# A change to a kernel

A Trainium2 kernel in raw Bass. Each change is traced through the code before it is run; then its result is given, and at the end why.

## The kernel

This version passes the check below.

~~~python
import concourse.bass as bass
import concourse.mybir as mybir
from concourse.alu_op_type import AluOpType as ALU
from contextlib import ExitStack
F32 = mybir.dt.float32
I32 = mybir.dt.int32
BF16 = mybir.dt.bfloat16
FP16 = mybir.dt.float16
ACT = mybir.ActivationFunctionType
AX = mybir.AxisListType
FIELDS, EMB, DENSE, BATCH = 40, 32, 16, 2048
LN_EPS = 1e-3
SLOTS = 4
GROUPS = FIELDS // SLOTS
CB = 512
BT = CB // 128
CHUNKS = BATCH // CB
HID1, HID2 = 512, 256
M1, M2 = HID1 // 128, HID2 // 128
ROW = SLOTS * EMB
PICK_P = 128
PICKED = ((2, 3, 12, 17), (19, 24, 32, 33), (34, 35, 36, 37))
PG = len(PICKED)
GATHERED = (38, 39, 4, 5, 7, 8, 9, 10, 13, 15, 16, 18, 25, 26, 31, 0, 11, 20, 21, 23, 29, 1, 6, 14, 22, 27, 28, 30)
FIELD_AT = [f for g in PICKED for f in g] + list(GATHERED)
PICK_V = [[10 if f in (4, 5) else 8 for f in g] for g in PICKED]
V_AT = [[sum(v[:r]) for r in range(SLOTS)] for v in PICK_V]
V_SUM = [sum(v) for v in PICK_V]
STAGE_AT = [sum(V_SUM[:g]) * EMB for g in range(PG + 1)]
PARTS = 3
PAIRS = []
for _s in range(GROUPS):
    PAIRS += [("full", _s, _q) for _q in range(_s)]
    if _s % 2:
        PAIRS.append(("diag", _s - 1, _s))
NP = len(PAIRS)
NH = 2 * NP
FIRST = [min(n for n, p in enumerate(PAIRS) if s in p[1:]) for s in range(GROUPS)]
DIAG = (((0, 1), (0, 2), (1, 3)), ((3, 0), (2, 1), (2, 3)))
W_START = [SLOTS * EMB * sum(1 if p[0] == "full" else 2 for p in PAIRS[:n]) for n in range(NP + 1)]
W_COLS = W_START[-1]
W_CUTS = [0] + [W_START[FIRST[s]] for s in (2, 4, 6, 8)] + [W_COLS]
T_RING = 3
U_RING = 6
X_RING = 12
X_COLS = 16
HOT_LEAD = 2
HOT_RING = 4
STAGE_SLOT = 3
assert STAGE_AT[-1] <= (X_RING - STAGE_SLOT) * BT * ROW
COLS_AT = {2: 3, 5: 4, 8: 5, 10: 6, 19: 7, 25: 8, 31: 9}
PICK_AT = {11: (0, 0), 12: (0, 1), 13: (0, 2), 14: (0, 3), 26: (1, 0), 27: (1, 1), 29: (1, 2), 30: (1, 3),
           44: (2, 0), 45: (2, 1), 47: (2, 2), 48: (2, 3)}
PIECES = list(PICK_AT.values())
OWN_PICKS = {0: [(2, 0), (2, 1)], 1: [(2, 2), (2, 3)]}
OWN_HOTS = {(0, 0): [(2, 0)], (0, 1): [(2, 1)], (1, 0): [(2, 2)], (1, 1): [(2, 3)]}
DW_EARLY = 4 * 8
def piece_blocks(g, k):
    return [v for v in (2 * k, 2 * k + 1) if v < max(PICK_V[g])]
MLP_KINDS = [("rows", 0), ("turn", 0)] + [("layer1", m) for m in range(M1)] + [("layer2", m) for m in range(M2)] \
    + [("layer3", 0)]
MLP_STEPS = len(MLP_KINDS)
MLP_PLACES = ((2,), (15,), (16,), (17,), (18,), (19,), (20, 21, 22, 23), (36, 37, 38, 39), (41, 42))
MLP_NEEDS = {"turn": 0, "layer1": 1, "layer2": 1 + M1, "layer3": MLP_STEPS - 2}
LN_OPS, ROOT_OP = 10, 5
LN_AT = {3 + n + (1 if n > ROOT_OP else 0): n for n in range(LN_OPS)}
ROOT_AT = 3 + ROOT_OP + 1
def block_no(c, g, v):
    at = [(gg, vv) for gg, k in PIECES for vv in piece_blocks(gg, k)]
    return c * len(at) + at.index((g, v))
BLOCKS = sum(len(piece_blocks(*piece)) for piece in PIECES)
def by_vector(c, v):
    return c == 0 or v % 2 == 0
def hots_made(c, g, v, vector):
    n = block_no(c, g, v) + 1
    first = min(n, BLOCKS)
    rest = [by_vector(1, vv) for gg, k in PIECES for vv in piece_blocks(gg, k)]
    later = sum(rest[i % BLOCKS] == vector for i in range(max(n - BLOCKS, 0)))
    return (first if vector else 0) + later
def side_uses():
    out = [("pick", 0, 0), ("pick", 0, 1)]
    for c in range(CHUNKS):
        for p in range(NP):
            if c == 0 and p in OWN_PICKS:
                out += [("pick", 0, g) for g, k in OWN_PICKS[p] if k == 0]
            if c > 0:
                out += [("mlp", c - 1, n) for n, places in enumerate(MLP_PLACES) if places[0] == p]
            if p in COLS_AT:
                out.append(("cols", c, COLS_AT[p]))
            if c + 1 < CHUNKS and p in PICK_AT and PICK_AT[p][1] == 0:
                out.append(("pick", c + 1, PICK_AT[p][0]))
    return out
SIDE = side_uses()
def tower(nc, ids, pick_ids, wide_scratch, pick_tables, iota, dense_ctx, tables, w_pairs, dense_w, dense_b, gamma, beta, eye, group_sum,
          w1, b1, w2, b2, w3, out):
    ctx = ExitStack()
    with ctx:
        def sb(name, shape, dt=F32):
            return ctx.enter_context(nc.sbuf_tensor(name, shape, dt))
        def sem(name):
            return ctx.enter_context(nc.semaphore(name))
        index = sb("index", [128, CHUNKS * len(GATHERED) * BT], I32)
        x_rows = sb("x_rows", [128, X_RING, BT, ROW])
        x_cols = sb("x_cols", [128, X_COLS, CB])
        w_sb = sb("w_sb", [128, W_COLS])
        parts = [sb(f"parts{g}", [PICK_P, PARTS, V_SUM[g] * EMB], BF16) for g in range(PG)]
        wide = sb("wide", [PICK_P, 2, SLOTS, CB], FP16)
        hot = sb("hot", [PICK_P, HOT_RING, SLOTS, CB], BF16)
        iota_sb = sb("iota_sb", [PICK_P, 2, 18])
        dw = sb("dw", [128, NH * 2, DENSE])
        u = sb("u", [128, U_RING, 2, CB])
        ident = sb("ident", [128, 128])
        gsum = sb("gsum", [128, DENSE])
        ones = sb("ones", [1, 128])
        db_row = sb("db_row", [1, DENSE])
        gamma_b = sb("gamma_b", [128, DENSE])
        beta_b = sb("beta_b", [128, DENSE])
        w1_sb = sb("w1_sb", [2 * DENSE, HID1])
        w2_sb = sb("w2_sb", [128, M1, HID2])
        w3_sb = sb("w3_sb", [128, M2])
        b1_sb = sb("b1_sb", [128, M1])
        b2_sb = sb("b2_sb", [128, M2])
        h_sums = sb("h_sums", [128, CB])
        h_rows = sb("h_rows", [128, BT, DENSE])
        ln_sum = sb("ln_sum", [128, BT])
        ln_mean = sb("ln_mean", [128, BT])
        ln_cent = sb("ln_cent", [128, BT, DENSE])
        ln_sq = sb("ln_sq", [128, BT, DENSE])
        ln_var = sb("ln_var", [128, BT])
        ln_ve = sb("ln_ve", [128, BT])
        ln_root = sb("ln_root", [128, BT])
        ln_rstd = sb("ln_rstd", [128, BT])
        ln_z = sb("ln_z", [128, BT, DENSE])
        ln_g = sb("ln_g", [128, BT, DENSE])
        z_rows = sb("z_rows", [128, BT, 2 * DENSE])
        z_cols = sb("z_cols", [2 * DENSE, CB])
        hid1 = sb("hid1", [128, M1, CB])
        hid2 = sb("hid2", [128, M2, CB])
        y_row = sb("y_row", [1, CB])
        stage = x_rows[0:PICK_P, STAGE_SLOT:, :, :].rearrange("p a b n -> p (a b n)")
        tables_sb = [stage[:, STAGE_AT[g]:STAGE_AT[g + 1]] for g in range(PG)]
        t_ps = ctx.enter_context(nc.psum_tensor("t_ps", [128, T_RING, 2, CB], F32))
        side_ps = ctx.enter_context(nc.psum_tensor("side_ps", [128, CB], F32))
        h_ps = ctx.enter_context(nc.psum_tensor("h_ps", [128, CB], F32))
        def last_ps(n):
            return t_ps[:, n // 2 % T_RING, n % 2, :]
        index_in = [sem(f"index_in{i}") for i in range(2)]
        gathered = [[sem(f"gathered{i}_{s}") for s in range(PG, GROUPS)] for i in range(2)]
        ids_cast, iota_in = sem("ids_cast"), sem("iota_in")
        table_in = [sem(f"table_in{g}") for g in range(PG)]
        wide_in = [sem(f"wide_in{i}") for i in range(2)]
        part_high, part_rest, part_mid, part_low = sem("part_high"), sem("part_rest"), sem("part_mid"), sem("part_low")
        hot_dve, hot_square, hot_act, hot_used = sem("hot_dve"), sem("hot_square"), sem("hot_act"), sem("hot_used")
        pick_ok = sem("pick_ok")
        ident_in, dw_in, dw_late_in, small_in = sem("ident_in"), sem("dw_in"), sem("dw_late_in"), sem("small_in")
        w_in = [sem(f"w_in{i}") for i in range(len(W_CUTS) - 1)]
        dense_in, y_out = sem("dense_in"), sem("y_out")
        cols_tp, cols_ok = sem("cols_tp"), sem("cols_ok")
        t_ok, u_ok, summed = sem("t_ok"), sem("u_ok"), sem("summed")
        h_out, memset_ok = sem("h_out"), sem("memset_ok")
        mlp_mm, mlp_act, ln_op, root = sem("mlp_mm"), sem("mlp_act"), sem("ln_op"), sem("root")
        block = ctx.enter_context(nc.Block())
        small = [(gsum[:, :], group_sum), (db_row[:, :], dense_b), (gamma_b[:, :], gamma.to_broadcast([128, DENSE])),
                 (beta_b[:, :], beta.to_broadcast([128, DENSE])), (w1_sb[:, :], w1),
                 (w2_sb[:, :, :], w2.rearrange("(k p) n -> p k n", p=128)),
                 (w3_sb[:, :], w3), (b1_sb[:, :], b1), (b2_sb[:, :], b2)]
        def half_no(c, p, half):
            return c * NH + 2 * p + half + 1
        def pair_no(c, p):
            return c * NP + p + 1
        def group_no(c, s):
            return c * PG + s + 1 if s < PG else c * (GROUPS - PG) + s - PG + 1
        def group_ok(s):
            return pick_ok if s < PG else cols_ok
        def mlp_no(c, n):
            return c * MLP_STEPS + n + 1
        def half_of(g, half):
            cut = V_AT[g][2] * EMB
            return slice(half * cut, cut if half == 0 else V_SUM[g] * EMB)
        def x_of(c, s):
            return (c * GROUPS + s) % X_COLS
        def ring_of(c, s):
            return (group_no(c, s) - 1) % X_RING
        @block.gpsimd
        def _(pool):
            pool.dma_start(wide_scratch, pick_ids).then_inc(ids_cast, 16)
            for c in range(CHUNKS):
                for s in range(PG, GROUPS):
                    if (c, s) == (0, PG):
                        pool.wait_ge(index_in[0], 16)
                    if (c, s) == (0, PG + 2):
                        pool.wait_ge(index_in[1], 16)
                    if (c, s) == (0, PG + STAGE_SLOT):
                        pool.wait_ge(part_low, 2 * PG)
                    if group_no(c, s) > X_RING:
                        pool.wait_ge(cols_tp, group_no(c, s) - X_RING)
                    for r in range(SLOTS):
                        for bt in range(BT):
                            n = ((group_no(c, s) - 1) * SLOTS + r) * BT + bt
                            pool.indirect_dma_start(
                                x_rows[:, ring_of(c, s), bt, r * EMB:(r + 1) * EMB], None, tables[FIELD_AT[SLOTS * s + r]],
                                bass.IndirectOffsetOnAxis(ap=index[:, n:n + 1], axis=0),
                            ).then_inc(gathered[c % 2][s - PG], 16)
        @block.sync
        def _(sp):
            def load_wide(c, g):
                n = c * PG + g
                if n >= 2:
                    cc, gg = divmod(n - 2, PG)
                    last = max(PICK_V[gg]) - 1
                    sp.wait_ge(hot_dve, hots_made(cc, gg, last, True))
                    if cc > 0:
                        sp.wait_ge(hot_act, hots_made(cc, gg, last, False))
                sp.dma_start(wide[:, n % 2, :, :].rearrange("p r n -> p (r n)"),
                             wide_scratch[n:n + 1, :].to_broadcast([PICK_P, SLOTS * CB])).then_inc(wide_in[n % 2], 16)
            first = 2 * SLOTS * BT
            sp.dma_start(index[:, 0:first], ids[:, 0:first]).then_inc(index_in[0], 16)
            def load_table(g):
                sp.dma_start(tables_sb[g], pick_tables[:, STAGE_AT[g]:STAGE_AT[g + 1]]).then_inc(table_in[g], 16)
            def load_w(i):
                sp.dma_start(w_sb[:, W_CUTS[i]:W_CUTS[i + 1]], w_pairs[:, W_CUTS[i]:W_CUTS[i + 1]]).then_inc(w_in[i], 16)
            def load_dw(tiles, landed):
                for k in range(SLOTS):
                    src = dense_w[k:k + 1, tiles]
                    sp.dma_start(dw[k * EMB:(k + 1) * EMB, tiles, :],
                                 src.to_broadcast([EMB, src.shape[1], DENSE])).then_inc(landed, 16)
            load_table(0)
            sp.dma_start(iota_sb[:, :, :], iota).then_inc(iota_in, 16)
            sp.wait_ge(ids_cast, 16)
            load_wide(0, 0)
            load_table(1)
            load_wide(0, 1)
            load_w(0)
            load_dw(slice(0, DW_EARLY), dw_in)
            load_table(2)
            load_wide(0, 2)
            load_w(1)
            sp.dma_start(index[:, first:], ids[:, first:]).then_inc(index_in[1], 16)
            sp.dma_start(ident[:, :], eye).then_inc(ident_in, 16)
            load_w(2)
            load_dw(slice(DW_EARLY, None), dw_late_in)
            for i in range(3, len(W_CUTS) - 1):
                load_w(i)
            for dst, src in small:
                sp.dma_start(dst, src).then_inc(small_in, 16)
            for c in range(1, CHUNKS):
                for g in range(PG):
                    load_wide(c, g)
        @block.scalar
        def _(act):
            def cols_out(c, s):
                if s < PG:
                    act.wait_ge(hot_used, block_no(c, s, max(PICK_V[s]) - 1) + 1)
                else:
                    act.wait_ge(cols_tp, group_no(c, s))
                if c * GROUPS + s >= X_COLS:
                    act.wait_ge(u_ok, half_no((c * GROUPS + s - X_COLS) // GROUPS, NP - 1, 1))
                nc.scalar.activation(x_cols[:, x_of(c, s), :], side_ps[:, :], ACT.Copy).then_inc(group_ok(s), 1)
            def split_high(g, half):
                act.wait_ge(table_in[g], 16)
                nc.scalar.activation(parts[g][:, 0, half_of(g, half)], tables_sb[g][:, half_of(g, half)], ACT.Copy)\
                  .then_inc(part_high, 1)
            def split_mid(g, half):
                act.wait_ge(part_rest, 2 * g + half + 1)
                nc.scalar.activation(parts[g][:, 1, half_of(g, half)], tables_sb[g][:, half_of(g, half)], ACT.Copy)\
                  .then_inc(part_mid, 1)
            def hots(c, g, v):
                n = block_no(c, g, v)
                if v <= 1:
                    act.wait_ge(wide_in[(c * PG + g) % 2], 16 * ((c * PG + g) // 2 + 1))
                if n >= HOT_RING:
                    act.wait_ge(hot_used, n - HOT_RING + 1)
                for half in (0, 1):
                    if v >= PICK_V[g][2 * half]:
                        continue
                    column = v + (8 if PICK_V[g][2 * half] == 10 else 0)
                    op = nc.scalar.activation(hot[:, n % HOT_RING, 2 * half:2 * half + 2, :],
                                              wide[:, (c * PG + g) % 2, 2 * half:2 * half + 2, :], ACT.Square,
                                              bias=iota_sb[:, 1, column:column + 1])
                op.then_inc(hot_square, 1)
                act.wait_ge(hot_square, hots_made(c, g, v, False))
                used = slice(0 if v < PICK_V[g][0] else 2, SLOTS)
                nc.scalar.activation(hot[:, n % HOT_RING, used, :], hot[:, n % HOT_RING, used, :], ACT.Relu,
                                     bias=1.0, scale=-1.0).then_inc(hot_act, 1)
            def sums_out(c):
                act.wait_ge(summed, pair_no(c, NP - 1))
                if c >= 1:
                    act.wait_ge(mlp_mm, mlp_no(c - 1, 0))
                nc.scalar.activation(h_sums[:, :], h_ps[:, :], ACT.Copy).then_inc(h_out, 1)
            def load_dense(c):
                if c >= 1:
                    act.wait_ge(mlp_mm, mlp_no(c - 1, 1))
                act.dma_start(z_rows[:, :, DENSE:2 * DENSE], dense_ctx[c].rearrange("(b p) n -> p b n", p=128))\
                   .then_inc(dense_in, 16)
            def norm_root(c):
                act.wait_ge(ln_op, c * LN_OPS + ROOT_OP + 1)
                nc.scalar.activation(ln_root[:, :], ln_ve[:, :], ACT.Sqrt).then_inc(root, 1)
            def mlp_step(c, n, ps):
                kind, m = MLP_KINDS[n]
                act.wait_ge(mlp_mm, mlp_no(c, n))
                if kind == "rows":
                    op = nc.scalar.activation(h_rows[:, :, :], ps[:, 0:BT * DENSE]
                                              .rearrange("p (b d) -> p b d", d=DENSE), ACT.Copy)
                elif kind == "turn":
                    op = nc.scalar.activation(z_cols[:, :], ps[0:2 * DENSE, :], ACT.Copy)
                elif kind == "layer1":
                    op = nc.scalar.activation(hid1[:, m, :], ps, ACT.Relu, bias=b1_sb[:, m:m + 1])
                elif kind == "layer2":
                    op = nc.scalar.activation(hid2[:, m, :], ps, ACT.Relu, bias=b2_sb[:, m:m + 1])
                else:
                    if c >= 1:
                        act.wait_ge(y_out, 16 * c)
                    op = nc.scalar.activation(y_row[:, :], ps[0:1, :], ACT.Copy)
                op.then_inc(mlp_act, 1)
                if kind == "layer3":
                    act.wait_ge(mlp_act, mlp_no(c, n))
                    act.dma_start(out[c:c + 1, :], y_row[:, :]).then_inc(y_out, 16)
            act.wait_ge(iota_in, 16)
            for g in range(PG):
                for half in (0, 1):
                    split_high(g, half)
                for half in (0, 1):
                    split_mid(g, half)
                if g == 1:
                    cols_out(0, 0)
            cols_out(0, 1)
            for c in range(CHUNKS):
                for p in range(NP):
                    if c == 0 and p in OWN_PICKS:
                        for g, k in OWN_PICKS[p]:
                            if k == (max(PICK_V[g]) - 1) // 2:
                                cols_out(0, g)
                    if c > 0:
                        if p == 1:
                            act.wait_ge(small_in, 16 * len(small))
                            sums_out(c - 1)
                            load_dense(c - 1)
                        if p == ROOT_AT:
                            norm_root(c - 1)
                        for n, places in enumerate(MLP_PLACES):
                            if p == places[-1]:
                                mlp_step(c - 1, n, side_ps[:, :])
                    if p in COLS_AT:
                        cols_out(c, COLS_AT[p])
                    if c + 1 < CHUNKS:
                        if p in PICK_AT and PICK_AT[p] == (PICK_AT[p][0], (max(PICK_V[PICK_AT[p][0]]) - 1) // 2):
                            cols_out(c + 1, PICK_AT[p][0])
                        if p + HOT_LEAD in PICK_AT:
                            g, k = PICK_AT[p + HOT_LEAD]
                            for v in piece_blocks(g, k):
                                if not by_vector(c + 1, v):
                                    hots(c + 1, g, v)
            sums_out(CHUNKS - 1)
            load_dense(CHUNKS - 1)
            for n in range(MLP_STEPS):
                mlp_step(CHUNKS - 1, n, last_ps(n))
                if n == 0:
                    norm_root(CHUNKS - 1)
            act.wait_ge(y_out, 16 * CHUNKS)
        @block.vector
        def _(dve):
            def multiply(c, p, half):
                kind, a, b = PAIRS[p]
                n = half_no(c, p, half) - 1
                dve.wait_ge(t_ok, n + 1)
                if p == 0 or max(a, b) > max(PAIRS[p - 1][1:]):
                    dve.wait_ge(group_ok(max(a, b)), group_no(c, max(a, b)))
                if n >= U_RING:
                    dve.wait_ge(summed, (n - U_RING) // 2 + 1)
                g = x_of(c, b if kind == "full" or half else a)
                nc.vector.tensor_tensor(u[:, n % U_RING], t_ps[:, n % T_RING],
                                        x_cols[:, g:g + 1, :].to_broadcast([128, 2, CB]), ALU.mult).then_inc(u_ok, 1)
            def over_rows(ap):
                return ap.unsqueeze(1).to_broadcast([128, BT, DENSE])
            def over_dense(ap):
                return ap.unsqueeze(2).to_broadcast([128, BT, DENSE])
            def norm_op(c, n):
                if n == 0:
                    dve.wait_ge(mlp_act, mlp_no(c, 0))
                else:
                    dve.wait_ge(ln_op, c * LN_OPS + n)
                if n == 0:
                    op = nc.vector.tensor_reduce(ln_sum[:, :], h_rows[:, :, :], AX.X, ALU.add)
                elif n == 1:
                    op = nc.vector.tensor_scalar(ln_mean[:, :], ln_sum[:, :], 1.0 / DENSE, None, ALU.mult)
                elif n == 2:
                    op = nc.vector.tensor_tensor(ln_cent[:, :, :], h_rows[:, :, :], over_dense(ln_mean[:, :]), ALU.subtract)
                elif n == 3:
                    op = nc.vector.tensor_tensor(ln_sq[:, :, :], ln_cent[:, :, :], ln_cent[:, :, :], ALU.mult)
                elif n == 4:
                    op = nc.vector.tensor_reduce(ln_var[:, :], ln_sq[:, :, :], AX.X, ALU.add)
                elif n == 5:
                    op = nc.vector.tensor_scalar(ln_ve[:, :], ln_var[:, :], 1.0 / DENSE, LN_EPS, ALU.mult, ALU.add)
                elif n == 6:
                    dve.wait_ge(root, c + 1)
                    op = nc.vector.reciprocal(ln_rstd[:, :], ln_root[:, :])
                elif n == 7:
                    op = nc.vector.tensor_tensor(ln_z[:, :, :], ln_cent[:, :, :], over_dense(ln_rstd[:, :]), ALU.mult)
                elif n == 8:
                    op = nc.vector.tensor_tensor(ln_g[:, :, :], ln_z[:, :, :], over_rows(gamma_b[:, :]), ALU.mult)
                else:
                    op = nc.vector.tensor_tensor(z_rows[:, :, 0:DENSE], ln_g[:, :, :], over_rows(beta_b[:, :]), ALU.add)
                op.then_inc(ln_op, 1)
            def split_rest(g, half):
                dve.wait_ge(part_high, 2 * g + half + 1)
                nc.vector.tensor_tensor(tables_sb[g][:, half_of(g, half)], tables_sb[g][:, half_of(g, half)],
                                        parts[g][:, 0, half_of(g, half)], ALU.subtract).then_inc(part_rest, 1)
            def split_low(g, half):
                dve.wait_ge(part_mid, 2 * g + half + 1)
                nc.vector.tensor_tensor(parts[g][:, 2, half_of(g, half)], tables_sb[g][:, half_of(g, half)],
                                        parts[g][:, 1, half_of(g, half)], ALU.subtract).then_inc(part_low, 1)
            def hots(c, g, v):
                n = block_no(c, g, v)
                if v <= 1:
                    dve.wait_ge(wide_in[(c * PG + g) % 2], 16 * ((c * PG + g) // 2 + 1))
                if n >= HOT_RING:
                    dve.wait_ge(hot_used, n - HOT_RING + 1)
                if len(set(PICK_V[g])) == 1:
                    op = nc.vector.tensor_scalar(hot[:, n % HOT_RING, :, :], wide[:, (c * PG + g) % 2, :, :],
                                                 iota_sb[:, 0, v:v + 1], None, ALU.is_equal)
                else:
                    for half in (0, 1):
                        if v >= PICK_V[g][2 * half]:
                            continue
                        column = v + (8 if PICK_V[g][2 * half] == 10 else 0)
                        op = nc.vector.tensor_scalar(hot[:, n % HOT_RING, 2 * half:2 * half + 2, :],
                                                     wide[:, (c * PG + g) % 2, 2 * half:2 * half + 2, :],
                                                     iota_sb[:, 0, column:column + 1], None, ALU.is_equal)
                op.then_inc(hot_dve, 1)
            nc.vector.memset(h_ps[:, :], 0.0).then_inc(memset_ok, 1)
            nc.vector.memset(ones[:, :], 1.0).then_inc(memset_ok, 1)
            nc.vector.memset(ln_ve[:, :], 1.0).then_inc(memset_ok, 1)
            split_rest(0, 0)
            split_rest(0, 1)
            split_low(0, 0)
            split_low(0, 1)
            dve.wait_ge(iota_in, 16)
            for g in (0, 1):
                for v in range(max(PICK_V[g])):
                    hots(0, g, v)
                    if v in (2, 3, 4, 5):
                        (split_rest if v < 4 else split_low)(g + 1, v % 2)
            for c in range(CHUNKS):
                for p in range(NP):
                    for half in (0, 1):
                        multiply(c, p, half)
                        if c == 0:
                            for g, k in OWN_HOTS.get((p, half), []):
                                for v in piece_blocks(g, k):
                                    hots(0, g, v)
                    if c + 1 < CHUNKS and p + HOT_LEAD + 1 in PICK_AT:
                        g, k = PICK_AT[p + HOT_LEAD + 1]
                        for v in piece_blocks(g, k):
                            if by_vector(c + 1, v):
                                hots(c + 1, g, v)
                    if c > 0 and p in LN_AT:
                        if LN_AT[p] == 0:
                            dve.wait_ge(small_in, 16 * len(small))
                        norm_op(c - 1, LN_AT[p])
            for n in range(LN_OPS):
                norm_op(CHUNKS - 1, n)
        @block.tensor
        def _(pe):
            def side_free(use):
                at = SIDE.index(use)
                if at > 0:
                    kind, c, n = SIDE[at - 1]
                    if kind in ("cols", "pick"):
                        pe.wait_ge(group_ok(n), group_no(c, n))
                    else:
                        pe.wait_ge(mlp_act, mlp_no(c, n))
            def transpose_rows(c, s):
                side_free(("cols", c, s))
                pe.wait_ge(gathered[c % 2][s - PG], 16 * SLOTS * BT * (c // 2 + 1))
                for bt in range(BT):
                    last = nc.tensor.transpose(side_ps[:, bt * 128:(bt + 1) * 128], x_rows[:, ring_of(c, s), bt, :],
                                               ident[:, :])
                last.then_inc(cols_tp, 1)
            def pick(c, g, v):
                n = block_no(c, g, v)
                if by_vector(c, v):
                    pe.wait_ge(hot_dve, hots_made(c, g, v, True))
                else:
                    pe.wait_ge(hot_act, hots_made(c, g, v, False))
                for part in range(PARTS):
                    for r in range(SLOTS):
                        if v < PICK_V[g][r]:
                            at = (V_AT[g][r] + v) * EMB
                            last = nc.tensor.matmul(side_ps[r * EMB:(r + 1) * EMB, :], parts[g][:, part, at:at + EMB],
                                                    hot[:, n % HOT_RING, r, :], start=v == 0 and part == 0,
                                                    stop=v == PICK_V[g][r] - 1 and part == PARTS - 1)
                last.then_inc(hot_used, 1)
            def pick_piece(c, g, k):
                if k == 0:
                    side_free(("pick", c, g))
                for v in piece_blocks(g, k):
                    pick(c, g, v)
            def products(c, p, half):
                kind, a, b = PAIRS[p]
                n = half_no(c, p, half) - 1
                if n >= T_RING:
                    pe.wait_ge(u_ok, n - T_RING + 1)
                at = W_START[p]
                for i in range(2):
                    if kind == "full":
                        r = 2 * half + i
                        rows = slice(r * EMB, (r + 1) * EMB)
                        last = nc.tensor.matmul(t_ps[:, n % T_RING, i, :], w_sb[rows, at:at + ROW],
                                                x_cols[rows, x_of(c, a), :], start=True, stop=True)
                    else:
                        rows = slice(2 * i * EMB, 2 * (i + 1) * EMB)
                        w = at + half * ROW
                        last = nc.tensor.matmul(t_ps[:, n % T_RING, i, :], w_sb[rows, w:w + ROW],
                                                x_cols[rows, x_of(c, b if half else a), :], start=True, stop=True)
                last.then_inc(t_ok, 1)
            def sums(c, p):
                for half in (0, 1):
                    n = half_no(c, p, half) - 1
                    pe.wait_ge(u_ok, n + 1)
                    for i in range(2):
                        r = 2 * half + i
                        last = nc.tensor.matmul(h_ps[32 * r:32 * r + DENSE, :], dw[:, 4 * p + r, :],
                                                u[:, n % U_RING, i, :], start=p == 0, stop=p == NP - 1)
                last.then_inc(summed, 1)
            def mlp_step(c, n, ps, share=0, shares=1):
                kind, m = MLP_KINDS[n]
                if n >= 1 and share == 0:
                    pe.wait_ge(mlp_act, mlp_no(c, MLP_NEEDS[kind]))
                if kind == "rows":
                    pe.wait_ge(h_out, c + 1)
                    for bt in range(BT):
                        dst = ps[:, bt * DENSE:(bt + 1) * DENSE]
                        nc.tensor.matmul(dst, h_sums[:, bt * 128:(bt + 1) * 128], gsum[:, :], start=True, stop=False)
                        last = nc.tensor.matmul(dst, ones[:, :], db_row[:, :], start=False, stop=True)
                elif kind == "turn":
                    pe.wait_ge(ln_op, (c + 1) * LN_OPS)
                    pe.wait_ge(dense_in, 16 * (c + 1))
                    for bt in range(BT):
                        last = nc.tensor.transpose(ps[0:2 * DENSE, bt * 128:(bt + 1) * 128], z_rows[:, bt, :], ident[:, :])
                elif kind == "layer1":
                    last = nc.tensor.matmul(ps, w1_sb[:, m * 128:(m + 1) * 128], z_cols[:, :], start=True, stop=True)
                elif kind == "layer2":
                    for k in range(share * M1 // shares, (share + 1) * M1 // shares):
                        last = nc.tensor.matmul(ps, w2_sb[:, k, m * 128:(m + 1) * 128], hid1[:, k, :],
                                                start=k == 0, stop=k == M1 - 1)
                else:
                    for k in range(share * M2 // shares, (share + 1) * M2 // shares):
                        last = nc.tensor.matmul(ps[0:1, :], w3_sb[:, k:k + 1], hid2[:, k, :],
                                                start=k == 0, stop=k == M2 - 1)
                if share == shares - 1:
                    last.then_inc(mlp_mm, 1)
            for g in (0, 1):
                pe.wait_ge(part_low, 2 * (g + 1))
                for k in range(-(-max(PICK_V[g]) // 2)):
                    pick_piece(0, g, k)
            pe.wait_ge(memset_ok, 3)
            pe.wait_ge(pick_ok, group_no(0, 1))
            for c in range(CHUNKS):
                for p in range(NP):
                    if p == 0 or max(PAIRS[p][1:]) > max(PAIRS[p - 1][1:]):
                        pe.wait_ge(group_ok(max(PAIRS[p][1:])), group_no(c, max(PAIRS[p][1:])))
                    for i, at in enumerate(W_CUTS[:-1]):
                        if c == 0 and at == W_START[p]:
                            pe.wait_ge(w_in[i], 16)
                    products(c, p, 0)
                    products(c, p, 1)
                    if c > 0:
                        for n, places in enumerate(MLP_PLACES):
                            if p in places:
                                if p == places[0]:
                                    side_free(("mlp", c - 1, n))
                                mlp_step(c - 1, n, side_ps[:, :], places.index(p), len(places))
                    if c == 0 and p in OWN_PICKS:
                        for g, k in OWN_PICKS[p]:
                            if k == 0:
                                pe.wait_ge(part_low, 2 * (g + 1))
                            pick_piece(0, g, k)
                    if p in COLS_AT:
                        if (c, p) == (0, min(COLS_AT)):
                            pe.wait_ge(ident_in, 16)
                        transpose_rows(c, COLS_AT[p])
                    if c + 1 < CHUNKS and p in PICK_AT:
                        pick_piece(c + 1, *PICK_AT[p])
                    if p > 0:
                        if c == 0 and p == 1:
                            pe.wait_ge(dw_in, 16 * SLOTS)
                        if c == 0 and 4 * (p - 1) == DW_EARLY:
                            pe.wait_ge(dw_late_in, 16 * SLOTS)
                        if c > 0 and p == 1:
                            pe.wait_ge(h_out, c)
                        sums(c, p - 1)
                    elif c > 0:
                        sums(c - 1, NP - 1)
                        if c == 1:
                            pe.wait_ge(small_in, 16 * len(small))
            sums(CHUNKS - 1, NP - 1)
            for n in range(MLP_STEPS):
                mlp_step(CHUNKS - 1, n, last_ps(n))
def kernel(**inputs):
    import numpy as np
    import concourse.bacc as bacc
    from concourse.bass_utils import run_bass_kernel_spmd
    arr = {k: np.asarray(v) for k, v in inputs.items()}
    w_in, dense_in = arr["L0_rec_W"], arr["L0_rec_dense_w"]
    w_pairs = np.zeros((SLOTS, EMB, W_COLS), np.float32)
    dense_w = np.zeros((SLOTS, NH * 2, DENSE), np.float32)
    def place(at, tile, fi, fj, r, s):
        lo, hi = min(fi, fj), max(fi, fj)
        pair = lo * (FIELDS - 1) - lo * (lo - 1) // 2 + hi - lo - 1
        w_pairs[r, :, at + s * EMB:at + (s + 1) * EMB] = w_in[pair] if fi < fj else w_in[pair].T
        dense_w[s, tile] = dense_in[pair]
    for p, (kind, a, b) in enumerate(PAIRS):
        if kind == "full":
            for r in range(SLOTS):
                for s in range(SLOTS):
                    place(W_START[p], 4 * p + r, FIELD_AT[SLOTS * a + r], FIELD_AT[SLOTS * b + s], r, s)
        else:
            for half, g in enumerate((a, b)):
                for i in range(2):
                    for r, s in DIAG[i]:
                        place(W_START[p] + half * ROW, 4 * p + 2 * half + i, FIELD_AT[SLOTS * g + r],
                              FIELD_AT[SLOTS * g + s], r, s)
    ids = arr["ids"].reshape(CHUNKS, BT, 128, FIELDS)[:, :, :, list(GATHERED)]
    ids = ids.transpose(2, 0, 3, 1).reshape(128, CHUNKS * len(GATHERED) * BT)
    pick_tables = np.zeros((PICK_P, STAGE_AT[-1]), np.float32)
    for g, fields in enumerate(PICKED):
        for r, f in enumerate(fields):
            at, table = STAGE_AT[g] + V_AT[g][r] * EMB, arr[f"tbl_{f}"]
            padded = np.zeros((PICK_P * PICK_V[g][r], EMB), np.float32)
            padded[:len(table)] = table
            pick_tables[:, at:at + PICK_V[g][r] * EMB] = padded.reshape(PICK_P, -1)
    rows = np.concatenate([v * np.arange(PICK_P)[:, None] + np.arange(v)[None, :] for v in (8, 10)], axis=1)
    data = {
        "ids": ids,
        "pick_ids": arr["ids"][:, [f for g in PICKED for f in g]].reshape(CHUNKS, CB, PG, SLOTS).transpose(0, 2, 3, 1)
        .reshape(CHUNKS * PG, SLOTS * CB),
        "pick_tables": pick_tables,
        "iota": np.stack([rows, -rows], axis=1).astype(np.float32),
        "dense_ctx": arr["dense_ctx"].reshape(CHUNKS, CB, DENSE),
        **{f"tbl_{f}": arr[f"tbl_{f}"] for f in range(FIELDS)},
        "w_pairs": w_pairs.reshape(SLOTS * EMB, W_COLS),
        "dense_w": dense_w,
        "dense_b": arr["L0_rec_dense_b"].reshape(1, DENSE),
        "gamma": arr["L0_rec_gamma"].reshape(1, DENSE),
        "beta": arr["L0_rec_beta"].reshape(1, DENSE),
        "eye": np.eye(128, dtype=np.float32),
        "group_sum": np.tile(np.eye(32, DENSE, dtype=np.float32), (SLOTS, 1)),
        "w1": arr["W_top1"],
        "b1": np.ascontiguousarray(arr["b_top1"].reshape(M1, 128).T),
        "w2": arr["W_top2"],
        "b2": np.ascontiguousarray(arr["b_top2"].reshape(M2, 128).T),
        "w3": np.ascontiguousarray(arr["W_top3"].reshape(M2, 128).T),
    }
    nc = bacc.Bacc("TRN2", target_bir_lowering=False, num_devices=1)
    arrays, aps = {}, {}
    for name, a in data.items():
        arrays[f"in_{name}"] = np.ascontiguousarray(a)
        aps[name] = nc.dram_tensor(f"in_{name}", a.shape, mybir.dt.from_np(a.dtype), kind="ExternalInput").ap()
    out = nc.dram_tensor("out", (CHUNKS, CB), F32, kind="ExternalOutput").ap()
    wide_scratch = nc.dram_tensor("wide_scratch", (CHUNKS * PG, SLOTS * CB), FP16).ap()
    tower(nc, aps["ids"], aps["pick_ids"], wide_scratch, aps["pick_tables"], aps["iota"], aps["dense_ctx"], [aps[f"tbl_{f}"] for f in range(FIELDS)], aps["w_pairs"], aps["dense_w"],
          aps["dense_b"], aps["gamma"], aps["beta"], aps["eye"], aps["group_sum"], aps["w1"], aps["b1"], aps["w2"],
          aps["b2"], aps["w3"], out)
    r = run_bass_kernel_spmd(nc, [arrays], core_ids=[0])
    return r.results[0]["out"].reshape(BATCH, 1)
~~~

## The check

Each version is built for the chip and then run in the instruction-level simulator with its race detector on. The run must end, and the outputs must be finite and agree with the reference within bounds. A version can fail by a data race, a semaphore race, a deadlock, NaN or inf, wrong values, a read of memory that it has not written, or a refusal by the build. The simulator fills memory that was never written with NaN and refuses most reads of bytes that still belong to an earlier tile. The race detector takes semaphore waits and drains, with what follows from them, as order. Queue order serves between TensorE's matmuls and transposes, except in the row-tile case below; on another engine it does not order a compute instruction's write after an earlier compute instruction's read, whatever the distance. It also counts as data races, when nothing orders them, two engines on one PSUM bank and 32-partition quadrant, reads included; two matmuls from different row tiles of one tiling mode into one bank and quadrant; and two Pool instructions in which different Q7 cores both read or both write the same 16 partitions, the cores being counted from each operand's start partition. A wait on an engine's compute instruction covers its earlier compute instructions. Most reads of SBUF or PSUM bytes last written under another tensor's name are refused, padding included.

## Change 1, to the kernel above

~~~diff
--- before.py
+++ after.py
@@ -48,7 +48,8 @@
 HOT_RING = 4
 STAGE_SLOT = 3
 assert STAGE_AT[-1] <= (X_RING - STAGE_SLOT) * BT * ROW
-COLS_AT = {2: 3, 5: 4, 8: 5, 10: 6, 19: 7, 25: 8, 31: 9}
+TURNS = CB // 32
+COLS_AT = {FIRST[s] - 3: s for s in range(PG, GROUPS)}
 PICK_AT = {11: (0, 0), 12: (0, 1), 13: (0, 2), 14: (0, 3), 26: (1, 0), 27: (1, 1), 29: (1, 2), 30: (1, 3),
            44: (2, 0), 45: (2, 1), 47: (2, 2), 48: (2, 3)}
 PIECES = list(PICK_AT.values())
@@ -85,13 +86,11 @@
                 out += [("pick", 0, g) for g, k in OWN_PICKS[p] if k == 0]
             if c > 0:
                 out += [("mlp", c - 1, n) for n, places in enumerate(MLP_PLACES) if places[0] == p]
-            if p in COLS_AT:
-                out.append(("cols", c, COLS_AT[p]))
             if c + 1 < CHUNKS and p in PICK_AT and PICK_AT[p][1] == 0:
                 out.append(("pick", c + 1, PICK_AT[p][0]))
     return out
 SIDE = side_uses()
-def tower(nc, ids, pick_ids, wide_scratch, pick_tables, iota, dense_ctx, tables, w_pairs, dense_w, dense_b, gamma, beta, eye, group_sum,
+def tower(nc, ids, pick_ids, wide_scratch, pick_tables, iota, base_rows, dense_ctx, table, w_pairs, dense_w, dense_b, gamma, beta, eye, group_sum,
           w1, b1, w2, b2, w3, out):
     ctx = ExitStack()
     with ctx:
@@ -99,8 +98,9 @@
             return ctx.enter_context(nc.sbuf_tensor(name, shape, dt))
         def sem(name):
             return ctx.enter_context(nc.semaphore(name))
-        index = sb("index", [128, CHUNKS * len(GATHERED) * BT], I32)
-        x_rows = sb("x_rows", [128, X_RING, BT, ROW])
+        index = sb("index", [128, CHUNKS, GROUPS - PG, TURNS], I32)
+        base = sb("base", [128, GROUPS - PG], I32)
+        x_rows = sb("x_rows", [128, X_RING, TURNS, EMB])
         x_cols = sb("x_cols", [128, X_COLS, CB])
         w_sb = sb("w_sb", [128, W_COLS])
         parts = [sb(f"parts{g}", [PICK_P, PARTS, V_SUM[g] * EMB], BF16) for g in range(PG)]
@@ -155,7 +155,7 @@
         ident_in, dw_in, dw_late_in, small_in = sem("ident_in"), sem("dw_in"), sem("dw_late_in"), sem("small_in")
         w_in = [sem(f"w_in{i}") for i in range(len(W_CUTS) - 1)]
         dense_in, y_out = sem("dense_in"), sem("y_out")
-        cols_tp, cols_ok = sem("cols_tp"), sem("cols_ok")
+        index_ok, cols_ok = sem("index_ok"), sem("cols_ok")
         t_ok, u_ok, summed = sem("t_ok"), sem("u_ok"), sem("summed")
         h_out, memset_ok = sem("h_out"), sem("memset_ok")
         mlp_mm, mlp_act, ln_op, root = sem("mlp_mm"), sem("mlp_act"), sem("ln_op"), sem("root")
@@ -187,20 +187,18 @@
             for c in range(CHUNKS):
                 for s in range(PG, GROUPS):
                     if (c, s) == (0, PG):
-                        pool.wait_ge(index_in[0], 16)
+                        pool.wait_ge(index_ok, 1)
                     if (c, s) == (0, PG + 2):
-                        pool.wait_ge(index_in[1], 16)
+                        pool.wait_ge(index_ok, 3)
                     if (c, s) == (0, PG + STAGE_SLOT):
                         pool.wait_ge(part_low, 2 * PG)
                     if group_no(c, s) > X_RING:
-                        pool.wait_ge(cols_tp, group_no(c, s) - X_RING)
-                    for r in range(SLOTS):
-                        for bt in range(BT):
-                            n = ((group_no(c, s) - 1) * SLOTS + r) * BT + bt
-                            pool.indirect_dma_start(
-                                x_rows[:, ring_of(c, s), bt, r * EMB:(r + 1) * EMB], None, tables[FIELD_AT[SLOTS * s + r]],
-                                bass.IndirectOffsetOnAxis(ap=index[:, n:n + 1], axis=0),
-                            ).then_inc(gathered[c % 2][s - PG], 16)
+                        pool.wait_ge(cols_ok, group_no(c, s) - X_RING)
+                    for n in range(TURNS):
+                        pool.indirect_dma_start(
+                            x_rows[:, ring_of(c, s), n, :], None, table,
+                            bass.IndirectOffsetOnAxis(ap=index[:, c, s - PG, n:n + 1], axis=0),
+                        ).then_inc(gathered[c % 2][s - PG], 16)
         @block.sync
         def _(sp):
             def load_wide(c, g):
@@ -213,8 +211,8 @@
                         sp.wait_ge(hot_act, hots_made(cc, gg, last, False))
                 sp.dma_start(wide[:, n % 2, :, :].rearrange("p r n -> p (r n)"),
                              wide_scratch[n:n + 1, :].to_broadcast([PICK_P, SLOTS * CB])).then_inc(wide_in[n % 2], 16)
-            first = 2 * SLOTS * BT
-            sp.dma_start(index[:, 0:first], ids[:, 0:first]).then_inc(index_in[0], 16)
+            sp.dma_start(index[:, 0, 0:2, :], ids[:, 0, 0:2, :]).then_inc(index_in[0], 16)
+            sp.dma_start(base[:, :], base_rows).then_inc(index_in[0], 16)
             def load_table(g):
                 sp.dma_start(tables_sb[g], pick_tables[:, STAGE_AT[g]:STAGE_AT[g + 1]]).then_inc(table_in[g], 16)
             def load_w(i):
@@ -235,7 +233,8 @@
             load_table(2)
             load_wide(0, 2)
             load_w(1)
-            sp.dma_start(index[:, first:], ids[:, first:]).then_inc(index_in[1], 16)
+            sp.dma_start(index[:, 0, 2:, :], ids[:, 0, 2:, :]).then_inc(index_in[1], 16)
+            sp.dma_start(index[:, 1:, :, :], ids[:, 1:, :, :]).then_inc(index_in[1], 16)
             sp.dma_start(ident[:, :], eye).then_inc(ident_in, 16)
             load_w(2)
             load_dw(slice(DW_EARLY, None), dw_late_in)
@@ -249,13 +248,10 @@
         @block.scalar
         def _(act):
             def cols_out(c, s):
-                if s < PG:
-                    act.wait_ge(hot_used, block_no(c, s, max(PICK_V[s]) - 1) + 1)
-                else:
-                    act.wait_ge(cols_tp, group_no(c, s))
+                act.wait_ge(hot_used, block_no(c, s, max(PICK_V[s]) - 1) + 1)
                 if c * GROUPS + s >= X_COLS:
                     act.wait_ge(u_ok, half_no((c * GROUPS + s - X_COLS) // GROUPS, NP - 1, 1))
-                nc.scalar.activation(x_cols[:, x_of(c, s), :], side_ps[:, :], ACT.Copy).then_inc(group_ok(s), 1)
+                nc.scalar.activation(x_cols[:, x_of(c, s), :], side_ps[:, :], ACT.Copy).then_inc(pick_ok, 1)
             def split_high(g, half):
                 act.wait_ge(table_in[g], 16)
                 nc.scalar.activation(parts[g][:, 0, half_of(g, half)], tables_sb[g][:, half_of(g, half)], ACT.Copy)\
@@ -340,8 +336,6 @@
                         for n, places in enumerate(MLP_PLACES):
                             if p == places[-1]:
                                 mlp_step(c - 1, n, side_ps[:, :])
-                    if p in COLS_AT:
-                        cols_out(c, COLS_AT[p])
                     if c + 1 < CHUNKS:
                         if p in PICK_AT and PICK_AT[p] == (PICK_AT[p][0], (max(PICK_V[PICK_AT[p][0]]) - 1) // 2):
                             cols_out(c + 1, PICK_AT[p][0])
@@ -370,6 +364,10 @@
                 g = x_of(c, b if kind == "full" or half else a)
                 nc.vector.tensor_tensor(u[:, n % U_RING], t_ps[:, n % T_RING],
                                         x_cols[:, g:g + 1, :].to_broadcast([128, 2, CB]), ALU.mult).then_inc(u_ok, 1)
+            def cols(c, s):
+                dve.wait_ge(gathered[c % 2][s - PG], 16 * TURNS * (c // 2 + 1))
+                nc.vector.transpose(x_cols[:, x_of(c, s), :], x_rows[:, ring_of(c, s), :, :].rearrange("p n e -> p (n e)"))\
+                  .then_inc(cols_ok, 1)
             def over_rows(ap):
                 return ap.unsqueeze(1).to_broadcast([128, BT, DENSE])
             def over_dense(ap):
@@ -427,6 +425,9 @@
                                                      wide[:, (c * PG + g) % 2, 2 * half:2 * half + 2, :],
                                                      iota_sb[:, 0, column:column + 1], None, ALU.is_equal)
                 op.then_inc(hot_dve, 1)
+            dve.wait_ge(index_in[0], 32)
+            nc.vector.tensor_tensor(index[:, 0, 0:2, :], index[:, 0, 0:2, :],
+                                    base[:, 0:2].unsqueeze(2).to_broadcast([128, 2, TURNS]), ALU.add).then_inc(index_ok, 1)
             nc.vector.memset(h_ps[:, :], 0.0).then_inc(memset_ok, 1)
             nc.vector.memset(ones[:, :], 1.0).then_inc(memset_ok, 1)
             nc.vector.memset(ln_ve[:, :], 1.0).then_inc(memset_ok, 1)
@@ -438,6 +439,15 @@
             for g in (0, 1):
                 for v in range(max(PICK_V[g])):
                     hots(0, g, v)
+                    if (g, v) == (1, 6):
+                        dve.wait_ge(index_in[1], 32)
+                        nc.vector.tensor_tensor(index[:, 0, 2:, :], index[:, 0, 2:, :],
+                                                base[:, 2:].unsqueeze(2).to_broadcast([128, GROUPS - PG - 2, TURNS]),
+                                                ALU.add).then_inc(index_ok, 1)
+                        rest = [128, CHUNKS - 1, GROUPS - PG, TURNS]
+                        nc.vector.tensor_tensor(index[:, 1:, :, :], index[:, 1:, :, :],
+                                                base[:, :].unsqueeze(1).unsqueeze(3).to_broadcast(rest),
+                                                ALU.add).then_inc(index_ok, 1)
                     if v in (2, 3, 4, 5):
                         (split_rest if v < 4 else split_low)(g + 1, v % 2)
             for c in range(CHUNKS):
@@ -448,6 +458,8 @@
                             for g, k in OWN_HOTS.get((p, half), []):
                                 for v in piece_blocks(g, k):
                                     hots(0, g, v)
+                    if p in COLS_AT:
+                        cols(c, COLS_AT[p])
                     if c + 1 < CHUNKS and p + HOT_LEAD + 1 in PICK_AT:
                         g, k = PICK_AT[p + HOT_LEAD + 1]
                         for v in piece_blocks(g, k):
@@ -465,17 +477,10 @@
                 at = SIDE.index(use)
                 if at > 0:
                     kind, c, n = SIDE[at - 1]
-                    if kind in ("cols", "pick"):
-                        pe.wait_ge(group_ok(n), group_no(c, n))
+                    if kind == "pick":
+                        pe.wait_ge(pick_ok, group_no(c, n))
                     else:
                         pe.wait_ge(mlp_act, mlp_no(c, n))
-            def transpose_rows(c, s):
-                side_free(("cols", c, s))
-                pe.wait_ge(gathered[c % 2][s - PG], 16 * SLOTS * BT * (c // 2 + 1))
-                for bt in range(BT):
-                    last = nc.tensor.transpose(side_ps[:, bt * 128:(bt + 1) * 128], x_rows[:, ring_of(c, s), bt, :],
-                                               ident[:, :])
-                last.then_inc(cols_tp, 1)
             def pick(c, g, v):
                 n = block_no(c, g, v)
                 if by_vector(c, v):
@@ -575,10 +580,6 @@
                             if k == 0:
                                 pe.wait_ge(part_low, 2 * (g + 1))
                             pick_piece(0, g, k)
-                    if p in COLS_AT:
-                        if (c, p) == (0, min(COLS_AT)):
-                            pe.wait_ge(ident_in, 16)
-                        transpose_rows(c, COLS_AT[p])
                     if c + 1 < CHUNKS and p in PICK_AT:
                         pick_piece(c + 1, *PICK_AT[p])
                     if p > 0:
@@ -593,6 +594,7 @@
                         sums(c - 1, NP - 1)
                         if c == 1:
                             pe.wait_ge(small_in, 16 * len(small))
+                            pe.wait_ge(ident_in, 16)
             sums(CHUNKS - 1, NP - 1)
             for n in range(MLP_STEPS):
                 mlp_step(CHUNKS - 1, n, last_ps(n))
@@ -620,8 +622,11 @@
                     for r, s in DIAG[i]:
                         place(W_START[p] + half * ROW, 4 * p + 2 * half + i, FIELD_AT[SLOTS * g + r],
                               FIELD_AT[SLOTS * g + s], r, s)
-    ids = arr["ids"].reshape(CHUNKS, BT, 128, FIELDS)[:, :, :, list(GATHERED)]
-    ids = ids.transpose(2, 0, 3, 1).reshape(128, CHUNKS * len(GATHERED) * BT)
+    table = np.concatenate([arr[f"tbl_{f}"] for f in GATHERED])
+    at = np.cumsum([0] + [len(arr[f"tbl_{f}"]) for f in GATHERED[:-1]]).astype(np.int32)
+    base = np.repeat(at.reshape(GROUPS - PG, SLOTS).T, 32, axis=0)
+    ids = arr["ids"].reshape(CHUNKS, TURNS, 32, FIELDS)[:, :, :, list(GATHERED)].reshape(CHUNKS, TURNS, 32, GROUPS - PG, SLOTS)
+    ids = ids.transpose(4, 2, 0, 3, 1).reshape(128, CHUNKS, GROUPS - PG, TURNS)
     pick_tables = np.zeros((PICK_P, STAGE_AT[-1]), np.float32)
     for g, fields in enumerate(PICKED):
         for r, f in enumerate(fields):
@@ -637,7 +642,8 @@
         "pick_tables": pick_tables,
         "iota": np.stack([rows, -rows], axis=1).astype(np.float32),
         "dense_ctx": arr["dense_ctx"].reshape(CHUNKS, CB, DENSE),
-        **{f"tbl_{f}": arr[f"tbl_{f}"] for f in range(FIELDS)},
+        "table": table,
+        "base_rows": base,
         "w_pairs": w_pairs.reshape(SLOTS * EMB, W_COLS),
         "dense_w": dense_w,
         "dense_b": arr["L0_rec_dense_b"].reshape(1, DENSE),
@@ -658,7 +664,7 @@
         aps[name] = nc.dram_tensor(f"in_{name}", a.shape, mybir.dt.from_np(a.dtype), kind="ExternalInput").ap()
     out = nc.dram_tensor("out", (CHUNKS, CB), F32, kind="ExternalOutput").ap()
     wide_scratch = nc.dram_tensor("wide_scratch", (CHUNKS * PG, SLOTS * CB), FP16).ap()
-    tower(nc, aps["ids"], aps["pick_ids"], wide_scratch, aps["pick_tables"], aps["iota"], aps["dense_ctx"], [aps[f"tbl_{f}"] for f in range(FIELDS)], aps["w_pairs"], aps["dense_w"],
+    tower(nc, aps["ids"], aps["pick_ids"], wide_scratch, aps["pick_tables"], aps["iota"], aps["base_rows"], aps["dense_ctx"], aps["table"], aps["w_pairs"], aps["dense_w"],
           aps["dense_b"], aps["gamma"], aps["beta"], aps["eye"], aps["group_sum"], aps["w1"], aps["b1"], aps["w2"],
           aps["b2"], aps["w3"], out)
     r = run_bass_kernel_spmd(nc, [arrays], core_ids=[0])
~~~

### Trace

1. Hunks in diff order.
- Constants: `TURNS = CB // 32` = 16; `COLS_AT` is built from `FIRST`.
- `side_uses` loses "cols". `tower` takes `base_rows` and one `table`.
- `index` becomes [128,4,7,16] I32, `base` [128,7] is new, and `x_rows` is [128,12,16,32].
- Semaphore `cols_tp` goes and `index_ok` comes.
- Pool: waits on `index_ok`, ring wait on `cols_ok`, 16 gathers per group into `x_rows[:, ring, n, :]`.
- SP: two DMAs on each of `index_in[0]` and `index_in[1]`.
- ACT: `cols_out` serves picks only, on `pick_ok`.
- DVE: new `cols` (32x32 transpose into `x_cols`) and three integer adds on `index`.
- PE: `transpose_rows` and its waits are removed; `ident_in` is waited on at c == 1.
- Host: concatenated table, `base`, new `ids` order.

2. Schedule numbers. `PAIRS` gives FIRST = 0,0,2,4,8,12,18,24,32,40 and NP = 50. `COLS_AT` = {1:3, 5:4, 9:5, 15:6, 21:7, 29:8, 37:9}. Keys are distinct and each precedes its group's first pair. `FIRST` is defined before `COLS_AT`.

3. Does the layout match? Host `ids.transpose(4, 2, 0, 3, 1)` gives partition 32r+b, then c, s, n, for batch 32n+b in the chunk. `base` is `at.reshape(7, 4).T` repeated 32 times, so row 32r+b, column s-3 holds the offset of `GATHERED[4(s-3)+r]`, the same field as `FIELD_AT[4s+r]`. The gather puts that row's 32 values at x_rows[32r+b, ring, n, :]. Transposing each 32x32 block in place gives out[32r+e, 32n+b], which is field r, element e, batch 32n+b. This is the column order that the picks and the MLP use. The Trainium skill's VectorE page says that this transpose works on independent 32x32 blocks; [128,512] divides in both dims. That page lists no fp32 limit, so the dtype is a small residual risk.

4. Are the integer adds exact and legal? VectorE computes in fp32, exact below 2^24. The sums are row numbers in the concatenated table; 2^24 rows of 32 fp32 would take 2 GiB. The vocabulary sizes are not printed, but such a size is implausible. The largest add has free dims 3, 7, 16, with `base` steps 0, 1, 0. The skill's scalar-operand page gives `s3s3d3_tt` three 3-D patterns, and the SBUF page carries partitions separately as a channel count, so three free dims fit. Input and output coincide element for element. All operands start at partition 0, so no two-quadrant case arises.

5. Who orders `index`? SP sends `index[:, 0, 0:2, :]` and `base`, 32 in total on `index_in[0]`; DVE waits for 32, the full count of both, adds, and raises `index_ok` to 1. Pool waits for 1 before groups 3 and 4. The other two DMAs total 32 on `index_in[1]`; DVE waits for 32 at (1, 6), and two adds bring `index_ok` to 3. Pool waits for 3 at s = 5, which covers all later chunks. The adds and the gathers in flight touch disjoint ranges. No partial DMA count is used.

6. Can the preamble lock? Before its `index_in[1]` DMAs SP needs `ids_cast`, Pool's first instruction, and for `load_wide(0, 2)` it needs hot_dve >= 8. All PICK_V are 8, so the eight hots of group 0 supply that before DVE reaches (1, 6). Group 1's hots need `hot_used`, from PE picks that depend on part_low 2 and 4 and on earlier hots: split_low(1, ..) is issued at g = 0, v = 4, 5. Pool's part_low 6 comes from g = 1, v = 4, 5. DVE then waits for `index_in[1]` only after supplying these. No cycle closes.

7. `x_rows` ring: groups 3, 4, 5 of chunk 0 take slots 0, 1, 2; the stage starts at slot 3 and group 6 waits for part_low 6. One slot is 16*32 = 512 elements, equal to BT*ROW, so the stage view still holds 3072 of 4608. Group number 13 waits for cols_ok 1, number 28 for 16; each means the DVE transpose that read the slot has completed.
`gathered` counts 16*16 = 256 per use, as before. Could chunk 2's increments meet chunk 0's wait? Number 15, (2,3), first waits for cols_ok 3, and the wait for (0,3) lies before increment 1. For position k the wait is k+2. It is ordered.

8. `x_cols` reuse: `cols` has no `u_ok` wait, whereas `cols_out` kept its own. Does DVE overwrite slots still read? Queue order does not order DVE's write after its earlier read, so a chain is needed. The tightest case is cols(1,6) at p = 15: index 16, slot 0, previously (0,0). Just before, multiply(1,15,1) has n = 131 and waits for summed >= (131-6)//2+1 = 63. Pair number 63 is later than 50, the last of chunk 0. `summed` is raised after PE's `pe.wait_ge(u_ok, n + 1)`, and each multiply waited for `t_ok`, so DVE reads and PE reads of chunk 0 are both covered. cols(2,3), index 23, replaces (0,7). cols(3,6), index 36, replaces (2,0), with n = 331 and summed >= 163, past 150. cols(3,3) replaces (1,7) under summed >= 149, past 100. The missing wait is implied in every case.
Write after write: ACT wrote (0,0), and DVE's `pick_ok` waits cover it. In reverse, ACT's (2,0) takes slot 4 from DVE's (0,4); ACT waits for u_ok 100, which covers DVE's earlier transpose.

9. Are new columns read after writing? PE waits for `cols_ok` before products at p = 4, 8, 12, 18 and so on. DVE's multiply waits for the same count at the same p, so its same-engine read is fenced by a semaphore. `cols_ok` has DVE as its sole incrementer, in order 3..9.
Can `cols` block a producer it needs? It needs only gathers; these need `cols_ok` of twelve groups earlier. PE at p = 4 waits for a transpose issued after multiply p = 1, whose products are already issued. No cycle.

10. `side_ps` with the turns removed: pick(1,0) at p = 11 now follows pick(0,2) and waits for pick_ok 3. In chunk 1, "rows" at p = 2 follows pick(1,2) and waits for pick_ok 6; pick(2,0) at 11 waits for mlp_act 1; "turn" at 15 waits for pick_ok 7. Layer2 occupies 20..23 and 36..39, picks 26..30 and 44..48, layer3 41..42. Occupations never interleave, and each PE overwrite waits for ACT's copy out. ACT's order at each p matches.

11. Removed waits: `ident` is now first read by the "turn" step in chunk 1, p = 15, after `pe.wait_ge(ident_in, 16)` at c == 1, p = 0. `cols_out` is called only with s < PG, so the narrowed body is enough. `base` adds 28 bytes, padding aside, with the other tensors' sizes unchanged.

12. Forecast: no fault found. The riskiest access is the DVE transpose overwriting `x_cols` with no wait of its own; `dve.wait_ge(summed, (n - U_RING) // 2 + 1)` in the preceding multiply closes it. Residual doubt lies in the fp32 block transpose and the three-free-dim integer add. The version should pass.

Verdict before the run: it passes the check (chance of passing: 88 in 100).

### Result

The version was refused by the build.

~~~text
AssertionError: integer add on dt.int32: in0 coalesces to more than two free dims as uint16 limbs (BoxedI64Pairs([[14, 128], [2, 2], [0, 16], [1, 2]])); slice it so at most one free dim is strided
  line 667, in kernel: tower(nc, aps["ids"], aps["pick_ids"], wide_scratch, aps["pick_tables"], aps["iota"], aps["base_rows"], aps["dense_ctx"], aps["table"], aps["w_pairs"], aps["dense_w"],
  line 354, in tower: @block.vector
  line 429, in _: nc.vector.tensor_tensor(index[:, 0, 0:2, :], index[:, 0, 0:2, :],
~~~

## Trying a fix

The build splits an int32 add into uint16 limbs and refuses in0 with more than two free dims. Its pairs `[14, 128], [2, 2], [0, 16], [1, 2]` fit `base`, though the code passes it second: row 7*2 = 14, two columns, 16 repeats, two limbs. `base[:, 0:2].unsqueeze(2).to_broadcast([128, 2, TURNS])`, added by the change, makes that pattern; the adds over `2:` and `1:` repeat it. The repair has to supply contiguous operands: `base` stored with its TURNS copies, and one add per later chunk, so `index_ok` ends at 2 + 3 = 5. Per-group adds would also do, with more instructions. Separately, the host loop's `at, table = ...` rebinds `table` before `"table": table`, so the concatenation is lost; it has to be built in `data`.

~~~diff
--- before.py
+++ after.py
@@ -100,5 +100,5 @@
             return ctx.enter_context(nc.semaphore(name))
         index = sb("index", [128, CHUNKS, GROUPS - PG, TURNS], I32)
-        base = sb("base", [128, GROUPS - PG], I32)
+        base = sb("base", [128, GROUPS - PG, TURNS], I32)
         x_rows = sb("x_rows", [128, X_RING, TURNS, EMB])
         x_cols = sb("x_cols", [128, X_COLS, CB])
@@ -190,5 +190,5 @@
                         pool.wait_ge(index_ok, 1)
                     if (c, s) == (0, PG + 2):
-                        pool.wait_ge(index_ok, 3)
+                        pool.wait_ge(index_ok, CHUNKS + 1)
                     if (c, s) == (0, PG + STAGE_SLOT):
                         pool.wait_ge(part_low, 2 * PG)
@@ -213,5 +213,5 @@
                              wide_scratch[n:n + 1, :].to_broadcast([PICK_P, SLOTS * CB])).then_inc(wide_in[n % 2], 16)
             sp.dma_start(index[:, 0, 0:2, :], ids[:, 0, 0:2, :]).then_inc(index_in[0], 16)
-            sp.dma_start(base[:, :], base_rows).then_inc(index_in[0], 16)
+            sp.dma_start(base[:, :, :], base_rows).then_inc(index_in[0], 16)
             def load_table(g):
                 sp.dma_start(tables_sb[g], pick_tables[:, STAGE_AT[g]:STAGE_AT[g + 1]]).then_inc(table_in[g], 16)
@@ -428,5 +428,5 @@
             dve.wait_ge(index_in[0], 32)
             nc.vector.tensor_tensor(index[:, 0, 0:2, :], index[:, 0, 0:2, :],
-                                    base[:, 0:2].unsqueeze(2).to_broadcast([128, 2, TURNS]), ALU.add).then_inc(index_ok, 1)
+                                    base[:, 0:2, :], ALU.add).then_inc(index_ok, 1)
             nc.vector.memset(h_ps[:, :], 0.0).then_inc(memset_ok, 1)
             nc.vector.memset(ones[:, :], 1.0).then_inc(memset_ok, 1)
@@ -443,10 +443,8 @@
                         dve.wait_ge(index_in[1], 32)
                         nc.vector.tensor_tensor(index[:, 0, 2:, :], index[:, 0, 2:, :],
-                                                base[:, 2:].unsqueeze(2).to_broadcast([128, GROUPS - PG - 2, TURNS]),
-                                                ALU.add).then_inc(index_ok, 1)
-                        rest = [128, CHUNKS - 1, GROUPS - PG, TURNS]
-                        nc.vector.tensor_tensor(index[:, 1:, :, :], index[:, 1:, :, :],
-                                                base[:, :].unsqueeze(1).unsqueeze(3).to_broadcast(rest),
-                                                ALU.add).then_inc(index_ok, 1)
+                                                base[:, 2:, :], ALU.add).then_inc(index_ok, 1)
+                        for cc in range(1, CHUNKS):
+                            nc.vector.tensor_tensor(index[:, cc, :, :], index[:, cc, :, :],
+                                                    base[:, :, :], ALU.add).then_inc(index_ok, 1)
                     if v in (2, 3, 4, 5):
                         (split_rest if v < 4 else split_low)(g + 1, v % 2)
@@ -623,7 +621,6 @@
                         place(W_START[p] + half * ROW, 4 * p + 2 * half + i, FIELD_AT[SLOTS * g + r],
                               FIELD_AT[SLOTS * g + s], r, s)
-    table = np.concatenate([arr[f"tbl_{f}"] for f in GATHERED])
     at = np.cumsum([0] + [len(arr[f"tbl_{f}"]) for f in GATHERED[:-1]]).astype(np.int32)
-    base = np.repeat(at.reshape(GROUPS - PG, SLOTS).T, 32, axis=0)
+    base = np.repeat(at.reshape(GROUPS - PG, SLOTS).T, 32, axis=0)[:, :, None].repeat(TURNS, axis=2)
     ids = arr["ids"].reshape(CHUNKS, TURNS, 32, FIELDS)[:, :, :, list(GATHERED)].reshape(CHUNKS, TURNS, 32, GROUPS - PG, SLOTS)
     ids = ids.transpose(4, 2, 0, 3, 1).reshape(128, CHUNKS, GROUPS - PG, TURNS)
@@ -643,5 +640,5 @@
         "iota": np.stack([rows, -rows], axis=1).astype(np.float32),
         "dense_ctx": arr["dense_ctx"].reshape(CHUNKS, CB, DENSE),
-        "table": table,
+        "table": np.concatenate([arr[f"tbl_{f}"] for f in GATHERED]),
         "base_rows": base,
         "w_pairs": w_pairs.reshape(SLOTS * EMB, W_COLS),
~~~

Every operand of the five adds is now one contiguous run, so the limb pattern has at most two free dims. Pool waits for all five increments before group 5. `base` grows from 28 to 448 bytes per partition, within a total near 196,000. The gathers read the concatenated table again. What remains unproven is the in-place limb add and the fp32 block transpose, neither of which the refused build reached. Chance of passing: 80 in 100.

The patched version passed the check.

The run confirms that contiguous operands satisfy the builder's rule, and its values agree with the reference; it was not run on a chip. The patch cures both faults, for the check. It gives up the compact `base` and the single add over the later chunks, now three. The cure of `table` was not tested alone. Twice the try says "has to" where it should not: by the message, an operand that keeps two free dims is accepted too, so contiguous operands are enough but not required, and another name for the loop's `table` would have kept the concatenation as well as building it in `data`.

## Why change 1 failed

The builder refuses a VectorE int32 `tensor_tensor` add in which an operand keeps more than two free dims after coalescing, with every int32 element already split in two limbs. The rule comes from the message alone. A step of 0 with a count above 1 does not merge with the limb pair, so a broadcast along the innermost dim costs one dim more than it seems to. Before the change `index` came from the host complete, one table per field, and no integer add existed.

The second fault is one of Python names. `table` held the concatenation, then the loop over `PICKED` bound it again, ending with field 37's table, before `data` was built. The offsets in `base` were computed earlier and stayed right, so the gathers would have used them on a table that they do not describe. The build stopped first, so no run showed what that gives. Before the change `data` read each `arr[f"tbl_{f}"]` directly, and the loop's name did no harm.

On a chip. The build refuses this version, so no program exists and nothing reaches a chip.

The trace in hindsight. Step 4 went wrong. It tested only the largest add, against "`s3s3d3_tt` three 3-D patterns", counting int32 elements with "base steps 0, 1, 0". It assumed that a VectorE int32 add is built as one plain fp32 instruction. The printed code shows `index` and `base` both declared I32 and `base` broadcast along its innermost dim, but counting limbs needed the builder's rule, which the trace did not have.

Step 3 went wrong as well, and this the code alone showed. It checked the offsets and the order of the concatenated table, but did not follow the name `table` from its assignment to `"table": table`. The line `at, table = STAGE_AT[g] + V_AT[g][r] * EMB, arr[f"tbl_{f}"]` stands between them, unchanged and so outside the diff's marked lines.

Step 12 kept "the three-free-dim integer add" as residual doubt, yet the build already stopped at the two-dim one, which step 5 traced only for ordering. The recounted numbers of steps 2, 7, 8 and 10 hold.

To carry over. When a change adds a VectorE `tensor_tensor` add on int32, split every element into two uint16 limbs, merge the dims that run on contiguously, keep an innermost broadcast as its own dim, and count each operand's free dims. By this message more than two is refused. When it adds a Python name, follow that name through the unchanged lines up to its use: a loop may bind it again.
